# Transformer block: windowed attention, then routed experts and a shared expert

A Trainium2 kernel in raw Bass, and a series of changes to it. Each change is traced through the code, then its result is given.

Each engine runs its own program and semaphores order them all. `attention_steps` software-pipelines `NP` blocks of 256 tokens through projection, windowed attention, the second norm and routing, with each stage lagging the one before it. GpSimd then scatters token rows by `dispatch` into `slots_d`, whose rows were pre-filled by `fill_slots`. `lagged_steps` runs the `NE` = 32 experts with two buffers: slots are loaded into `xg`, multiplied in PSUM banks 2 to 7, and scattered by `scatter` into `pairs_d`, which `zero_pairs` has cleared. Last, `load_results` brings the pair results back through eight `results` slots and `combine` adds them to `x_all`, which the Scalar engine's queue stores.

## The inputs

The reference program's inputs, by name, type and shape:

~~~text
L0_attn_x: float32 [4, 1024, 128]
L0_attn_Wqkv: float32 [128, 384]
L0_attn_Wout: float32 [128, 128]
L0_ffn_group_centroids: float32 [8, 128]
L0_ffn_expert_centroids: float32 [32, 128]
L0_ffn_bias: float32 [32]
L0_ffn_wg: float32 [32, 128, 256]
L0_ffn_wu: float32 [32, 128, 256]
L0_ffn_wd: float32 [32, 256, 128]
L0_ffn_sg: float32 [128, 256]
L0_ffn_su: float32 [128, 256]
L0_ffn_sd: float32 [256, 128]
~~~

## The kernel

This version passes the check below. Parts that the changes do not touch are left out, as marked.

~~~python
from collections import namedtuple
from contextlib import ExitStack
import concourse.bass as bass
from concourse import mybir
F32 = mybir.dt.float32
F32R = mybir.dt.float32r
BF16 = mybir.dt.bfloat16
U32 = mybir.dt.uint32
ALU = mybir.AluOpType
ACT = mybir.ActivationFunctionType
AX = mybir.AxisListType
P = 128
H, DH, WIN = 16, 8, 64
HALF = DH // 2
STRIP = 64
NS = P // STRIP
NG = H // NS
NPART = 6
Q_SLOTS = ((0, 1, 3), (3, 1, 2), (5, 1, 1))
K_SLOTS = ((1, 2, 3), (0, 4, 2), (2, 1, 1))
PEN_ROW = NPART * DH
PW = 2 * P
NX = 4
NU = PW // P * H // 4
NEG = -1e30
NE, NGR, TOPG, TOPK = 32, 8, 4, 4
EPG = NE // NGR
FF = 256
EPS = 1e-5
Tile = namedtuple("Tile", "n half b")
def tile_of(half, b):
    return Tile(2 * half + b, half, b)
def constants(N, T):
# ... lines 34 to 45 left out
    fields = {
# ... lines 47 to 53 left out
        "numbers": np.tile(np.arange(NE), (P, 1)),
        "first": np.tile(np.arange(NE) * (cap // P), (P, 1)),
        "limit": np.tile((np.arange(NE) + 1) * cap, (P, 1)),
# ... lines 57 to 65 left out
def block_kernel(nc, x, w_qkv, w_out, group_c, expert_c, bias, w_g, w_u, w_d, s_g, s_u, s_d, const, out, where, cap):
    BT, T, D = x.shape
    N = BT * T
    NT = N // P
    NP = N // PW
    NSLOT = NE * cap
    ST = cap // P
    ROW = D + 2
    OOB = float(1 << 20)
    QK_SCALE = float(DH) ** -0.5
    CH = cap // 2
    TAB = where["cos"][0]
    NM = N // 512
    DRAIN = 3
    EARLY = 6
    NR = 16
    CSTEPS = 2
    GROUPS = ((0, 2), (2, 4), (4, 12), (12, 20), (20, 28), (28, 32))
    def group_of(n):
        return [g for g, (first, last) in enumerate(GROUPS) if first <= 2 * n < last][0]
    NB = 3
    NZERO = 8
    FILL_ROWS = (0, 64, 112, P)
    NFILL = 4
    assert all(n * ST >= PW * k for k, n in enumerate(FILL_ROWS[:3])) and cap <= 3 * PW
    assert D == P and cap % P == 0 and NT % 2 == 0 and H * DH == D and T % PW == 0 and T // PW == NX
    x_v = x.rearrange("b (t p) d -> p (b t) d", p=P)
    out_v = out.rearrange("b (t p) d -> p (b t) d", p=P)
    slots_d = nc.dram_tensor("expert_slots", [NSLOT, ROW], F32, kind="Internal").ap()
    pairs_d = nc.dram_tensor("pair_results", [N * TOPK, D], F32, kind="Internal").ap()
    q_d = nc.dram_tensor("rotated_queries", [NP, NPART, DH, NS, NG * PW], BF16, kind="Internal").ap()
    k_d = nc.dram_tensor("rotated_keys", [NP, NPART, DH, NS, NG * (WIN + PW)], BF16, kind="Internal").ap()
    slots_v = slots_d.rearrange("(e p j) c -> e p (j c)", p=P, j=ST)
    pairs_v = pairs_d.rearrange("(p t k) d -> t p (k d)", p=P, k=TOPK)
    with ExitStack() as ctx:
        def sb(name, shape, dt=F32, stack=None):
            return (stack or ctx).enter_context(nc.sbuf_tensor(name, shape, dt))
        def sem(name):
            return ctx.enter_context(nc.semaphore(name))
        bank_pairs = [ctx.enter_context(nc.psum_tensor(f"banks{i}", [P, 2, 512], F32)) for i in range(4)]
# ... lines 106 to 110 left out
        def field(name):
            at, n = where[name]
            return cst[:, at:at + n]
# ... lines 114 to 180 left out
        sidx = sb("sidx", [P, NB, 2, TOPK], U32)
        sgw = sb("sgw", [P, FF])
        suw = sb("suw", [P, FF])
        sdw = sb("sdw", [P, 2, D])
        wgu = sb("wgu", [P, 2, 2, FF])
        wdn = sb("wdn", [P, 2, 2, D])
        fill = sb("fill", [P, ST, ROW])
        zero = sb("zero", [P, TOPK * D])
        xg = sb("xg", [P, 2, ST, ROW])
        ypair = sb("ypair", [P, 2, ST, 2])
        yidx = sb("yidx", [P, 2, ST], U32)
        with ExitStack() as attention_only:
            qS = sb("qS", [P, NX, NG, PW], BF16, attention_only)
            kS = sb("kS", [P, NX, NG, WIN + PW], BF16, attention_only)
            pt = sb("pt", [P, NU, 512], F32, attention_only)
            vals = sb("vals", [P, 2, 2, 2, H, 32], F32, attention_only)
        wgu_parts = sb("wgu_parts", [P, 2, 2, 2, FF], F32R)
# ... lines 198 to 204 left out
        zeroed cent_sum cent_len cent_unit centT_done centT_evac casts pick_cast fills swapped strip_fill strip_pen key_lead
        st1_done mv1_done ve1_ready n_pow off1_ready xn_ready xnT_done xnT_evac proj_done rope_c rope_s rope_sum split_hi split_rest split_mid split_lo
        qk_written v_done v_evac v_prev vals_zero p1_scores p1_reduced negm mT_done mT_evac
        p2_scores exp_done pv_done pv_evac pvT_done recip onorm oT_done oT_evac wout_done x1_ready ln2 powers_set w_pow off2_ready unit_ready xf_ready xf_copied
        xfT_done xfT_evac router_done sc_ready route gate_exp gate_done marks_added sel_ready acc_ready pos_done
        pos_read slots slot_ready sh_gu sh_act sh_mul sh_down sh_added
        xgT_done xgT_hi xgT_lo wgu_hi wgu_lo gu_done h_act h_mul down_done y_evac ypair_ready yidx_ready half_sum comb_step stored""".split()
        S = namedtuple("Semaphores", names)(*[sem(n) for n in names])
        strips = [sem(f"strips{b}") for b in range(NX)]
        filled = [sem(f"filled{b}") for b in range(len(FILL_ROWS) - 1)]
        dispatched = [sem(f"dispatched{b}") for b in range(NB)]
        wgu_arrived = [sem(f"wgu_arrived{b}") for b in range(2)]
        wdn_arrived = [sem(f"wdn_arrived{b}") for b in range(2)]
# ... lines 218 to 220 left out
        def wait(eng, s, value):
            if not (isinstance(value, int) and value < 1):
                eng.wait_ge(s, value)
        def hold(eng):
            eng.nop(nofuse=True)
        def attention_steps(step):
            for tau in range(-1, NP + 6):
                step(*[tau - k if 0 <= tau - k < NP else None for k in (-1, 0, 2, 3, 4, 5, 6)])
        def lagged_steps(eng, step, count, ahead):
            FIRST = 3
            LAST = FIRST + (count - 1 - FIRST) // 2 * 2
            lags = range(-1 if ahead else 0, 2)
            def straight(n):
                step(*[tile_of((n - k) // 2, (n - k) % 2) if 0 <= n - k < count else None for k in lags])
            for n in range(-1 if ahead else 0, FIRST):
                straight(n)
            with eng.Fori(0, (LAST - FIRST) // 2) as i:
                for c in range(2):
                    step(*[tile_of(i + (FIRST + c - k) // 2, (FIRST + c - k) % 2) for k in lags])
            for n in range(LAST, count + 1):
                straight(n)
        block = ctx.enter_context(nc.Block())
        @block.sync
        def _(sp):
            sp.dma_start(x_all[:, 0:4, :], x_v[:, 0:4, :]).then_inc(S.x_first, 16)
            sp.dma_start(cst[:, :], const[:, 0:TAB]).then_inc(S.const_loaded, 16)
            sp.dma_start(x_all[:, 4:12, :], x_v[:, 4:12, :]).then_inc(S.x_next, 16)
            sp.dma_start(tabs[:, :, :], const[:, TAB:TAB + 2 * T].rearrange("p (w t) -> p w t", w=2))\
              .then_inc(S.tab_loaded, 16)
            sp.wait_ge(S.wqkv_loaded, 16)
            sp.dma_start(x_all[:, 12:NT, :], x_v[:, 12:NT, :]).then_inc(S.x_loaded, 16)
            def load_wgu(e, c):
                sp.dma_start(wgu[:, c, 0], w_g[e]).then_inc(wgu_arrived[c], 16)
                sp.dma_start(wgu[:, c, 1], w_u[e]).then_inc(wgu_arrived[c], 16)
            def load_wdn(e, c):
                sp.dma_start(wdn[:, c], w_d[e].rearrange("(h p) n -> p h n", p=P)).then_inc(wdn_arrived[c], 16)
            def load_slots(e, c):
                sp.dma_start(xg[:, c].rearrange("p j c -> p (j c)"), slots_v[e]).then_inc(xg_arrived[c], 16)
            def zero_pairs():
                per = NT // NZERO
                for i in range(NZERO):
                    sp.dma_start(pairs_d.rearrange("(p t k) d -> p t (k d)", p=P, k=TOPK)[:, i * per:(i + 1) * per],
                                 zero[:, :].unsqueeze(1).broadcast_to([P, per, TOPK * D])).then_inc(S.zeroed, 16)
            def fill_slots(part, first, last):
                per = NE // NFILL
                lo, hi = FILL_ROWS[part:part + 2]
                for i in range(first, last):
                    sp.dma_start(slots_v[i * per:(i + 1) * per, lo:hi].rearrange("e p c -> p e c"),
                                 fill[lo:hi, :, :].rearrange("p j c -> p (j c)").unsqueeze(1)
                                 .broadcast_to([hi - lo, per, ST * ROW])).then_inc(filled[part], 16)
            def write_part(m, a):
                for w, (to, (first, step, count), lead) in enumerate(((q_d, Q_SLOTS[a], WIN), (k_d, K_SLOTS[a], 0))):
                    if w and a == 0:
                        sp.wait_ge(S.key_lead, m + 1)
                    rows = to[m, first:first + step * (count - 1) + 1:step].rearrange("n d s (g t) -> (d s g) n t", g=NG)
                    sp.dma_start(rows, parts[:, m % 2, a, w, lead:].unsqueeze(1)
                                 .broadcast_to([P, count, WIN + PW - lead])).then_inc(S.qk_written, 16)
            sp.wait_ge(S.fill_done, 3)
            fill_slots(0, 0, 2)
            sp.wait_ge(S.strip_fill, 2)
            for m in range(NP):
                sp.wait_ge(S.split_hi, m + 1)
                write_part(m, 0)
                sp.wait_ge(S.split_mid, m + 1)
                write_part(m, 1)
# ... lines 286 to 289 left out
                if m == 0:
                    sp.wait_ge(S.strip_pen, 1)
                for strip, given in ((qS, q_d), (kS, k_d)):
                    for s in range(NS):
                        sp.dma_start(strip[STRIP * s:STRIP * s + PEN_ROW, m % NX].rearrange("p g t -> p (g t)"),
                                     given[m, :, :, s].rearrange("r d t -> (r d) t")).then_inc(strips[m % NX], 16)
                if m < 2:
                    fill_slots(0, 2 + m, 3 + m)
                elif m < 2 * len(FILL_ROWS) - 2:
                    fill_slots(m // 2, m % 2 * 2, m % 2 * 2 + 2)
                if m == NX:
                    sp.dma_start(sgw[:, :], s_g).then_inc(S.w_loaded, 16)
                    sp.dma_start(suw[:, :], s_u).then_inc(S.w_loaded, 16)
                    sp.dma_start(sdw[:, :, :], s_d.rearrange("(c p) n -> p c n", c=2)).then_inc(S.w_loaded, 16)
                    for e in range(2):
                        load_wgu(e, e)
                        load_wdn(e, e)
            sp.wait_ge(S.zero_done, 1)
            zero_pairs()
            for b in range(NB):
                sp.wait_ge(dispatched[b], 16 * 2 * TOPK * len(range(b, NP, NB)))
            for e in range(2):
                load_slots(e, e)
            def reload(e, c):
                sp.wait_ge(S.xgT_done, 2 * (e - 1))
                sp.wait_ge(S.ypair_ready, e - 1)
                load_slots(e, c)
                sp.wait_ge(S.wgu_lo, e - 1)
                load_wgu(e, c)
            def reload_down(e, c):
                sp.wait_ge(S.down_done, e - 1)
                load_wdn(e, c)
            reload(2, 0)
# ... lines 323 to 329 left out
            for b in range(2):
                sp.wait_ge(y_sent[b], 16 * ST * (NE // 2))
            sp.wait_ge(S.zeroed, 16 * NZERO)
            pairs_in = pairs_d.rearrange("(p t k) d -> p t (k d)", p=P, k=TOPK)
            def load_results(q):
                c = q % (NR // 2)
                sp.dma_start(results[c].rearrange("p t k d -> p (t k d)"),
                             pairs_in[:, 2 * q:2 * q + 2, :].rearrange("p t c -> p (t c)")).then_inc(r_arrived[c], 16)
            for q in range(NR // 2):
                load_results(q)
            for q in range(NR // 2, NT // 2):
                sp.wait_ge(S.comb_step, CSTEPS * (q - NR // 2 + 1))
                load_results(q)
        @block.gpsimd
        def _(pool):
            g = nc.gpsimd
            g.memset(mhalf[:, :], -0.5).then_inc(S.cent_len, 1)
            g.memset(powers[:, 0], -0.5).then_inc(S.powers_set, 1)
            g.memset(powers[:, 1], 0.5).then_inc(S.powers_set, 1)
            g.memset(powers[:, 2], -0.5).then_inc(S.powers_set, 1)
            g.memset(fill[:, :, 0:D], 0.0).then_inc(S.fill_done, 1)
            g.memset(fill[:, :, D:D + 1], OOB).then_inc(S.fill_done, 1)
            g.memset(fill[:, :, D + 1:ROW], 0.0).then_inc(S.fill_done, 1)
            g.memset(qS[:, :, :, :].rearrange("p x g t -> p (x g t)").bitcast(F32), 1.0019378662109375).then_inc(S.strip_fill, 1)
            def first_power(group):
                first, last = GROUPS[group]
                pool.wait_ge(S.ve1_ready, group + 1)
                pool.wait_ge(S.cent_len, 1)
                g.tensor_tensor(pn[:, first:last], ve1[:, first:last], mhalf[:, 0:last - first], ALU.pow).then_inc(S.n_pow, 1)
            first_power(0)
            first_power(1)
# ... lines 361 to 364 left out
            g.memset(kS[:, :, :, :].rearrange("p x g t -> p (x g t)").bitcast(F32), 0.0).then_inc(S.strip_fill, 1)
            g.memset(zero[:, :], 0.0).then_inc(S.zero_done, 1)
            g.memset(xT_all[:, 0:WIN], 0.0).then_inc(S.fills, 1)
            g.memset(mp[:, :, :, :], 0.0).then_inc(S.fills, 1)
            pool.wait_ge(S.vals_zero, 1)
            g.memset(vals[:, :, :, :, :, DH:DH + 1], 1.0).then_inc(S.fills, 1)
            def step(n, f, p, s, w, r, z):
                y = z - 1 if z is not None and 0 < z and z - 1 + 4 < NP else None
                def dispatch(m, j, k):
                    g.indirect_dma_start(
                        out=slots_d, out_offset=bass.IndirectOffsetOnAxis(ap=sidx[:, m % NB, j, k:k + 1], axis=0),
                        in_=xfe[:, m % NB, j, k, :], in_offset=None, bounds_check=NSLOT - 1,
                        oob_is_err=False).then_inc(dispatched[m % NB], 16)
                def paced(maxima_done):
                    if p is not None:
                        pool.wait_ge(S.p1_reduced, NU * p + maxima_done)
                        hold(pool)
# ... lines 382 to 385 left out
                def marked():
                    pool.wait_ge(S.route, 16 * r + 16)
                    wait(pool, S.pos_done, r)
                    if r == 0:
                        pool.wait_ge(S.casts, 6)
                    g.tensor_tensor(oh2[:, :, :, :], oh[:, :, 0:2], oh[:, :, 2:TOPK], ALU.add).then_inc(S.marks_added, 1)
                    pool.wait_ge(S.marks_added, 2 * r + 1)
                    m = marks[:, r % 2]
                    g.tensor_tensor(m[:, 1:3], oh2[:, :, 0], oh2[:, :, 1], ALU.add).then_inc(S.sel_ready, 1)
                    pool.wait_ge(S.sel_ready, r + 1)
                    wait(pool, S.acc_ready, r)
                    g.tensor_tensor(sum2[:, :], m[:, 1], m[:, 2], ALU.add).then_inc(S.marks_added, 1)
                    pool.wait_ge(S.marks_added, 2 * r + 2)
                    g.tensor_tensor(marks[:, 1 - r % 2, 0], m[:, 0], sum2[:, :], ALU.add).then_inc(S.acc_ready, 1)
                def ready(m):
                    if m < len(FILL_ROWS) - 1:
                        pool.wait_ge(filled[m], 16 * NFILL)
                    pool.wait_ge(S.xf_copied, m + 1)
                    pool.wait_ge(S.xf_ready, 2 * m + 2)
                    pool.wait_ge(S.gate_done, 2 * m + 2)
                    pool.wait_ge(S.slot_ready, m + 1)
                    hold(pool)
                def behind(signal, value):
                    pool.wait_ge(signal, value)
                    hold(pool)
                def lengths_raised():
                    pool.wait_ge(S.ln2, 6 * w + 6)
                    if w == 0:
                        pool.wait_ge(S.powers_set, 3)
                    wait(pool, S.xf_ready, 2 * (w - 1))
                    wait(pool, S.unit_ready, w - 1)
                    g.tensor_tensor(pout[:, w % 2], pin[:, :, :], powers[:, :, :], ALU.pow).then_inc(S.w_pow, 1)
# ... lines 418 to 475 left out
                if z is not None:
                    dispatch(z, 1, 0)
                if r is not None:
                    marked()
            attention_steps(step)
            pool.wait_ge(S.zeroed, 16 * NZERO)
            def scatter(e, c, more):
                pool.wait_ge(S.yidx_ready, e + 1)
                for j in range(ST):
                    if j == 3 and more:
                        pool.wait_ge(S.h_mul, 4 * e + 8)
                    pool.wait_ge(S.y_evac, ST * e + (j + 1))
                    hold(pool)
                    g.indirect_dma_start(
                        out=pairs_d, out_offset=bass.IndirectOffsetOnAxis(ap=yidx[:, c, j:j + 1], axis=0),
                        in_=yout[:, c, j, :], in_offset=None, bounds_check=N * TOPK - 1,
                        oob_is_err=False).then_inc(y_sent[c], 16)
            with pool.Fori(0, NE // 2 - 1) as i:
                for c in range(2):
                    scatter(2 * i + c, c, True)
            scatter(NE - 2, 0, True)
            scatter(NE - 1, 1, False)
        @block.scalar
        def _(act):
            a = nc.scalar
            act.dma_start(wqkv[:, :], w_qkv).then_inc(S.wqkv_loaded, 16)
            act.dma_start(cent[0:NGR, :], group_c).then_inc(S.cent_loaded, 16)
            act.dma_start(cent[NGR:NGR + NE, :], expert_c).then_inc(S.cent_loaded, 16)
# ... lines 504 to 509 left out
            a.copy(vals[:, :, :, :, :, :].rearrange("p x j b h c -> p (x j b h c)"),
                   field("zero").broadcast_to([P, 2 * 2 * 2 * H * 32])).then_inc(S.vals_zero, 1)
            def shared_silu(m, halves=(0, 1)):
                for h in halves:
                    act.wait_ge(S.sh_gu, 4 * m + (2 * h + 1))
                    wait(act, S.sh_down, m - 1)
                    a.activation(sact[:, m % 2, h], bank[h][:, :], ACT.Silu).then_inc(S.sh_act, 1)
            def step(n, f, p, s, w, r, z):
                def exponentials(j, c):
                    if s is not None:
                        wait(act, S.pv_done, 2 * (s - 1) + (j + 1))
                        for st in range(NS):
                            u = 4 * j + NS * c + st
                            act.wait_ge(S.p2_scores, NU * s + (u + 1))
                            a.activation(pt[:, u], bank[2 + st][:, :], ACT.Exp, scale=QK_SCALE).then_inc(S.exp_done, 1)
                def values_out(m, j):
                    if m is not None:
                        act.wait_ge(S.pv_done, 2 * m + (j + 1))
                        wait(act, S.pvT_done, 2 * m - 1 + j)
                        a.copy(pvT[:, j], bank[6][:, :]).then_inc(S.pv_evac, 1)
                def turned_out():
                    act.wait_ge(S.xfT_done, r + 1)
                    a.copy(xfT_all[:, r * PW:(r + 1) * PW], bank[5][:, 0:PW]).then_inc(S.xfT_evac, 1)
                def middle():
                    if f is not None:
                        act.wait_ge(S.split_rest, f + 1)
                        a.copy(parts[:, f % 2, 1, :, WIN:], r1[:, :, :]).then_inc(S.split_mid, 1)
                values_out(w, 1)
                if f is not None:
                    act.wait_ge(S.xnT_done, f + 1)
                    a.copy(xT_all[:, WIN + f * PW:WIN + (f + 1) * PW], bank[5][:, 0:PW]).then_inc(S.xnT_evac, 1)
                if n is not None:
                    act.wait_ge(S.off1_ready, group_of(n) + 1)
# ... lines 543 to 595 left out
                if p is not None:
# ... lines 597 to 602 left out
                    b = p % 2
                    a.copy(vals[:, b, :, 1, :, 0:DH], new).then_inc(S.v_evac, 1)
                    a.copy(vals[WIN:P, b, :, 0, :, 0:DH], new[0:WIN]).then_inc(S.v_evac, 1)
                    a.copy(vals[0:WIN, b, 1, 0, :, 0:DH], new[WIN:P, 0]).then_inc(S.v_evac, 1)
                    if p:
                        act.wait_ge(S.v_evac, 3 * p)
                        a.copy(vals[0:WIN, b, 0, 0, :, 0:DH], vals[WIN:P, 1 - b, 1, 1, :, 0:DH]).then_inc(S.v_prev, 1)
                if s is not None:
                    middle()
                if f == 1:
                    a.copy(pick[:, :, :], field("head_rows").unsqueeze(2).broadcast_to([P, NG, P])).then_inc(S.pick_cast, 1)
                exponentials(1, 1)
                if p is not None:
                    act.wait_ge(S.mT_done, p + 1)
                    wait(act, S.p2_scores, NU * p)
                    a.copy(mT[:, :], bank[7][:, :].bitcast(BF16)[:, 0:PW]).then_inc(S.mT_evac, 1)
            attention_steps(step)
            for m in range(DRAIN, EARLY):
                shared_silu(m)
            def expert_step(en, e, ed):
                def silu(ch):
                    for h in range(2):
                        act.wait_ge(S.gu_done, 8 * e.n + (4 * ch + 2 * h + 1))
                        a.activation(hact[:, e.b, h, ch * CH:(ch + 1) * CH], bank[2 + h][:, 0:CH], ACT.Silu)\
                         .then_inc(S.h_act, 1)
                if en is not None:
                    act.wait_ge(wgu_arrived[en.b], 32 * (en.half + 1))
                    wait(act, S.gu_done, 8 * (en.n - 1))
                    a.copy(wgu_parts[:, en.b, 0], wgu[:, en.b]).then_inc(S.wgu_hi, 1)
                if e is not None:
                    wait(act, S.down_done, e.n - 1)
                    silu(0)
                if ed is not None:
                    act.wait_ge(S.down_done, ed.n + 1)
                    wait(act, y_sent[ed.b], 16 * ST * ed.half)
                    act.wait_ge(S.ypair_ready, ed.n + 1)
                    hold(act)
                    for j in range(ST):
                        a.activation(yout[:, ed.b, j], bank[6 + j // 4][:, j % 4 * D:(j % 4 + 1) * D], ACT.Copy,
                                     scale=ypair[:, ed.b, j, 1:2]).then_inc(S.y_evac, 1)
                if e is not None:
                    silu(1)
            lagged_steps(act, expert_step, NE, True)
            for m in range(EARLY, NM):
                shared_silu(m)
            with act.Fori(0, NT // 2) as i:
                act.wait_ge(S.comb_step, CSTEPS * (i + 1))
                act.dma_start(out_v[:, bass.ds(2 * i, 2), :], x_all[:, bass.ds(2 * i, 2), :]).then_inc(S.stored, 16)
            act.wait_ge(S.stored, 16 * NT // 2)
        @block.tensor
        def _(pe):
            mm = nc.tensor.matmul
            pe.wait_ge(S.const_loaded, 16)
            pe.wait_ge(S.wqkv_loaded, 16)
            def shared_gate_up(m, halves=(0, 1)):
# ... lines 658 to 662 left out
                for h in halves:
                    cols = slice(h * P, (h + 1) * P)
                    wait(pe, S.sh_act, 2 * m + (h - 1) if m else 0)
                    mm(bank[h][:, :], sgw[:, cols], xfT_all[:, m * 512:(m + 1) * 512], start=True, stop=True).then_inc(S.sh_gu, 1)
                    wait(pe, S.sh_mul, 2 * m + (h - 1) if m else 0)
                    mm(bank[2 + h][:, :], suw[:, cols], xfT_all[:, m * 512:(m + 1) * 512], start=True, stop=True)\
                      .then_inc(S.sh_gu, 1)
            def shared_down(m):
                pe.wait_ge(S.sh_mul, 2 * m + 2)
                if m == 0:
                    pe.wait_ge(S.onorm, NP)
                if m == 1:
                    pe.wait_ge(S.x1_ready, NP)
                wait(pe, S.sh_added, m - 1)
                for j in range(4):
                    for h in range(2):
                        last = mm(bank[6 + m % 2][:, j * D:(j + 1) * D], sact[:, m % 2, h, j * P:(j + 1) * P], sdw[:, h, :],
                                  start=(h == 0), stop=(h == 1))
                last.then_inc(S.sh_down, 1)
# ... lines 682 to 756 left out
                def norm_turned():
                    pe.wait_ge(S.xn_ready, 2 * f + 2)
                    if z is not None:
                        pe.wait_ge(S.sc_ready, z + 1)
                    wait(pe, S.rope_s, f)
                    for j in range(2):
                        last = nc.tensor.transpose(bank[5][:, j * P:(j + 1) * P], xn[:, j], ident)
                    last.then_inc(S.xnT_done, 1)
# ... lines 765 to 795 left out
                def routed():
                    pe.wait_ge(S.xfT_evac, r + 1)
                    for j in range(2):
                        at = PW + j * (NGR + NE)
                        last = mm(bank[5][:, at:at + NGR + NE], xfT_all[:, r * PW + j * P:r * PW + (j + 1) * P],
                                  centT[:, :], start=True, stop=True)
                    last.then_inc(S.router_done, 1)
# ... lines 803 to 912 left out
            pe.wait_ge(S.sh_mul, 2 * EARLY)
            pe.wait_ge(S.sh_added, EARLY)
            pe.wait_ge(S.pos_read, NP)
            pe.wait_ge(S.sc_ready, NP)
            def expert_step(en, e, ed):
                def gate_up(ch):
                    for h in range(2):
                        for w in range(2):
                            wait(pe, (S.h_act, S.h_mul)[w],
                                 4 * e.n + (2 * ch + h - 1) if not isinstance(e.n, int) or e.n else 2 * ch + h - 1)
                            for wp, xp in ((0, 0), (0, 1), (1, 0)):
                                last = mm(bank[2 + 2 * w + h][:, 0:CH],
                                          wgu_parts[:, e.b, wp, w, h * P:(h + 1) * P],
                                          xgT_parts[:, e.b, xp, ch * CH:(ch + 1) * CH],
                                          start=(wp + xp == 0), stop=(wp == 1))
                            last.then_inc(S.gu_done, 1)
                if en is not None:
                    pe.wait_ge(xg_arrived[en.b], 16 * (en.half + 1))
                    wait(pe, S.xgT_lo, 2 * en.n)
                    for j in range(ST):
                        tt = nc.tensor.transpose(bank[j // 4][:, j % 4 * P:(j % 4 + 1) * P], xg[:, en.b, j, 0:D],
                                                 ident[:, :])
                        if j == 3 or j == ST - 1:
                            tt.then_inc(S.xgT_done, 1)
                if e is not None:
                    pe.wait_ge(S.wgu_hi, e.n + 1)
                    pe.wait_ge(S.wgu_lo, e.n + 1)
                    pe.wait_ge(S.xgT_lo, 2 * e.n + 2)
                    gate_up(0)
                if ed is not None:
                    pe.wait_ge(wdn_arrived[ed.b], 16 * (ed.half + 1))
                    pe.wait_ge(S.h_mul, 4 * ed.n + 4)
                    wait(pe, S.y_evac, ST * ed.n)
                    for j in range(ST):
                        for h in range(2):
                            last = mm(bank[6 + j // 4][:, j % 4 * D:(j % 4 + 1) * D],
                                      hact[:, ed.b, h, j * P:(j + 1) * P], wdn[:, ed.b, h, :],
                                      start=(h == 0), stop=(h == 1))
                    last.then_inc(S.down_done, 1)
                if e is not None:
                    gate_up(1)
            lagged_steps(pe, expert_step, NE, True)
            pe.wait_ge(S.h_act, 4 * NE)
            pe.wait_ge(S.h_mul, 4 * NE)
            pe.wait_ge(S.y_evac, ST * NE)
            for m in range(EARLY, NM):
                shared_gate_up(m)
                if m > EARLY:
                    shared_down(m - 1)
            shared_down(NM - 1)
        @block.vector
        def _(dve):
            v = nc.vector
            v.memset(ones_b[:, :], 1.0).then_inc(S.casts, 1)
            dve.wait_ge(S.wqkv_loaded, 16)
            for w in range(2):
                given = wqkv[:, w * D:(w + 1) * D].rearrange("p (g s c i) -> p c i s g", s=NS, c=2, i=HALF)
# ... lines 970 to 972 left out
                v.tensor_copy(wp[:, w].rearrange("p (d s g) -> p d s g", s=NS, g=NG),
                              wqkv[:, w * D:(w + 1) * D].rearrange("p (g s d) -> p d s g", s=NS, d=DH))\
                 .then_inc(S.swapped, 1)
            def statistics(first, last):
                for t in range(first, last):
                    v.bn_stats(st1[:, t], x_all[:, t, :]).then_inc(S.st1_done, 1)
                for t in range(first, last):
                    dve.wait_ge(S.st1_done, t + 1)
                    hold(dve)
                    v.bn_aggr(mv1[:, t], st1[:, t]).then_inc(S.mv1_done, 1)
            def variances(group):
                first, last = GROUPS[group]
                dve.wait_ge(S.mv1_done, last)
                v.tensor_scalar(ve1[:, first:last], mv1[:, first:last, 1], EPS, None, ALU.add).then_inc(S.ve1_ready, 1)
            def offsets(group):
                first, last = GROUPS[group]
                dve.wait_ge(S.n_pow, group + 1)
                v.scalar_tensor_tensor(off1[:, first:last], mv1[:, first:last, 0], -1.0, pn[:, first:last], ALU.mult, ALU.mult)\
                 .then_inc(S.off1_ready, 1)
# ... lines 992 to 997 left out
            def shared_product(m, halves=(0, 1)):
                for h in halves:
                    dve.wait_ge(S.sh_act, 2 * m + (h + 1))
                    dve.wait_ge(S.sh_gu, 4 * m + (2 * h + 2))
                    v.tensor_tensor(sact[:, m % 2, h], sact[:, m % 2, h], bank[2 + h][:, :], ALU.mult).then_inc(S.sh_mul, 1)
            def shared_add(m):
                dve.wait_ge(S.sh_down, m + 1)
                xs = x_all[:, 4 * m:4 * m + 4, :]
                v.tensor_tensor(xs, xs, bank[6 + m % 2][:, :].rearrange("p (t d) -> p t d", d=D), ALU.add)\
                 .then_inc(S.sh_added, 1)
            def step(n, f, p, s, w, r, z):
                row = lambda t: x_all[:, t, :]
                by_group = lambda ap: ap.rearrange("p j (g e) -> p j g e", g=NGR)
                by_head = lambda bk: bk[:, :].rearrange("p (h d) -> p h d", h=H)
                def maxima(j, c):
                    dve.wait_ge(S.p1_scores, NU * p + 4 * j + NS * (c + 1))
                    v.tensor_reduce(mx[:, j, :, 4 * c:4 * c + 4], bank_pairs[0][:, :, :].rearrange("p s (c j) -> p s c j", c=4),
                                    AX.X, ALU.max).then_inc(S.p1_reduced, NS)
# ... lines 1016 to 1053 left out
                def rest():
                    dve.wait_ge(S.split_hi, f + 1)
                    wait(dve, S.split_mid, f)
                    v.tensor_tensor(r1[:, :, :], rr[:, :, :], parts[:, f % 2, 0, :, WIN:], ALU.subtract).then_inc(S.split_rest, 1)
                def low():
                    dve.wait_ge(S.split_mid, f + 1)
                    wait(dve, S.qk_written, 16 * 6 * (f - 1))
                    v.tensor_tensor(parts[:, f % 2, 2, :, WIN:], r1[:, :, :], parts[:, f % 2, 1, :, WIN:], ALU.subtract).then_inc(S.split_lo, 1)
# ... lines 1062 to 1069 left out
                def add_attention():
                    dve.wait_ge(S.wout_done, w + 1)
                    xs = x_all[:, 2 * w:2 * w + 2, :]
                    v.tensor_tensor(xs, xs, bank[7][:, PW:2 * PW].rearrange("p (j d) -> p j d", j=2), ALU.add)\
                     .then_inc(S.x1_ready, 1)
# ... lines 1075 to 1083 left out
                def lengths():
                    var = mv2[:, w % 2, :, 1]
                    dve.wait_ge(S.ln2, 6 * w + 4)
                    wait(dve, S.w_pow, w)
                    v.tensor_scalar(pin[:, 0:2], var.unsqueeze(1).broadcast_to([P, 2, 2]), EPS, None, ALU.add).then_inc(S.ln2, 1)
                    v.tensor_scalar(pin[:, 2], var, float(D), 1e-24 * EPS, ALU.mult, ALU.max).then_inc(S.ln2, 1)
                def second_norm():
                    dve.wait_ge(S.w_pow, r + 1)
                    wait(dve, S.xf_ready, 2 * r)
                    v.scalar_tensor_tensor(off2[:, :], mv2[:, r % 2, :, 0], -1.0, pout[:, r % 2, 0], ALU.mult, ALU.mult)\
                     .then_inc(S.off2_ready, 1)
                    v.tensor_tensor(unit[:, :], pout[:, r % 2, 1], pout[:, r % 2, 2], ALU.mult).then_inc(S.unit_ready, 1)
# ... lines 1096 to 1143 left out
                def mark():
                    dve.wait_ge(S.route, 16 * r + 14)
                    wait(dve, S.acc_ready, r)
                    v.tensor_tensor(oh[:, :, :, :], numbers.unsqueeze(1).unsqueeze(1).broadcast_to([P, 2, TOPK, NE]),
                                    ei8[:, :, 0:TOPK].unsqueeze(3).broadcast_to([P, 2, TOPK, NE]), ALU.is_equal)\
                     .then_inc(S.route, 1)
# ... lines 1150 to 1165 left out
                def gates():
                    dve.wait_ge(S.gate_exp, 2 * z + 2)
                    v.reciprocal(exr[:, :], exs[:, :]).then_inc(S.gate_done, 1)
                    dve.wait_ge(S.gate_done, 2 * z + 1)
                    v.tensor_tensor(xfe[:, z % NB, :, :, D + 1], ex4[:, :, :],
                                    exr[:, :].unsqueeze(2).broadcast_to([P, 2, TOPK]), ALU.mult).then_inc(S.gate_done, 1)
                def at(m, operation, *args):
                    if m is not None:
                        operation(*args)
# ... lines 1175 to 1220 left out
                if f == 0:
                    dve.wait_ge(S.const_loaded, 16)
                    for copy in (v.tensor_copy(ident_b[:, :], ident),
# ... lines 1224 to 1226 left out
                                 v.tensor_copy(marks[:, 0, 0], field("first"))):
                        copy.then_inc(S.casts, 1)
                    dve.wait_ge(S.cent_len, 3)
                    v.tensor_scalar(cent_sq[:, :], cent[:, :], cent_n[:, 2:3], None, ALU.mult).then_inc(S.cent_unit, 1)
                    dve.wait_ge(S.centT_done, 1)
                    v.tensor_copy(centT[:, :], bank[0][:, 0:NGR + NE]).then_inc(S.centT_evac, 1)
                    dve.wait_ge(S.strip_fill, 2)
                    v.tensor_copy(kS[:, 0, :, 0:WIN], field("pen").unsqueeze(2).broadcast_to([P, NG, WIN])).then_inc(S.strip_pen, 1)
            attention_steps(step)
            for m in range(DRAIN, EARLY):
                shared_product(m)
                shared_add(m - 1)
            shared_add(EARLY - 1)
            def combine(q):
                c = q % (NR // 2)
                dve.wait_ge(r_arrived[c], 16 * (q // (NR // 2) + 1))
                if q == 0:
                    dve.wait_ge(S.sh_added, NM)
                two = results[c]
                v.tensor_tensor(two[:, :, 0:2], two[:, :, 0:2], two[:, :, 2:TOPK], ALU.add).then_inc(S.half_sum, 1)
                xp = x_all[:, 2 * q:2 * q + 2, :]
                for k in range(2):
                    dve.wait_ge(S.half_sum, q + 1)
                    if k:
                        dve.wait_ge(S.comb_step, CSTEPS * q + 1)
                    v.tensor_tensor(xp, xp, two[:, :, k], ALU.add).then_inc(S.comb_step, 1)
            def expert_step(en, e, ed):
                def times_up(ch):
                    for h in range(2):
                        dve.wait_ge(S.h_act, 4 * e.n + (2 * ch + h + 1))
                        dve.wait_ge(S.gu_done, 8 * e.n + (4 * ch + 2 * h + 2))
                        hs = hact[:, e.b, h, ch * CH:(ch + 1) * CH]
                        v.tensor_tensor(hs, hs, bank[4 + h][:, 0:CH], ALU.mult).then_inc(S.h_mul, 1)
                if ed is not None:
                    dve.wait_ge(S.ypair_ready, ed.n + 1)
                    wait(dve, y_sent[ed.b], 16 * ST * ed.half)
                    v.tensor_copy(yidx[:, ed.b], ypair[:, ed.b, :, 0]).then_inc(S.yidx_ready, 1)
                if en is not None:
                    dve.wait_ge(xg_arrived[en.b], 16 * (en.half + 1))
                    wait(dve, S.gu_done, 8 * (en.n - 1))
                    hi, lo = xgT_parts[:, en.b, 0], xgT_parts[:, en.b, 1]
                    halves = ((bank[0], 0, 4 * P), (bank[1], 4 * P, cap))
                    for q, (bk, at, to) in enumerate(halves):
                        dve.wait_ge(S.xgT_done, 2 * en.n + (q + 1))
                        v.tensor_copy(hi[:, at:to], bk[:, 0:to - at]).then_inc(S.xgT_hi, 1)
                    for q, (bk, at, to) in enumerate(halves):
                        dve.wait_ge(S.xgT_hi, 2 * en.n + (q + 1))
                        v.tensor_tensor(lo[:, at:to], bk[:, 0:to - at], hi[:, at:to].bitcast(F32), ALU.subtract)\
                         .then_inc(S.xgT_lo, 1)
                if e is not None:
                    times_up(0)
                if en is not None:
                    dve.wait_ge(S.wgu_hi, en.n + 1)
                    v.tensor_tensor(wgu_parts[:, en.b, 1], wgu[:, en.b], wgu_parts[:, en.b, 0].bitcast(F32),
                                    ALU.subtract).then_inc(S.wgu_lo, 1)
                if e is not None:
                    times_up(1)
                if en is not None:
                    wait(dve, S.yidx_ready, en.n - 1)
                    wait(dve, S.y_evac, ST * (en.n - 1))
                    v.tensor_copy(ypair[:, en.b], xg[:, en.b, :, D:ROW]).then_inc(S.ypair_ready, 1)
            lagged_steps(dve, expert_step, NE, True)
            for m in range(EARLY, NM):
                shared_product(m)
                if m > EARLY:
                    shared_add(m - 1)
            shared_add(NM - 1)
            for q in range(NT // 2):
                combine(q)
_INS = ["L0_attn_x", "L0_attn_Wqkv", "L0_attn_Wout", "L0_ffn_group_centroids", "L0_ffn_expert_centroids",
        "L0_ffn_bias", "L0_ffn_wg", "L0_ffn_wu", "L0_ffn_wd", "L0_ffn_sg", "L0_ffn_su", "L0_ffn_sd"]
def kernel(**inputs):
    import numpy as _np
    import concourse.bacc as _bacc
    from concourse import mybir as _mybir
    from concourse.bass_utils import run_bass_kernel_spmd as _run
    nc = _bacc.Bacc("TRN2", target_bir_lowering=False, num_devices=1)
    arrays, args = {}, []
    for name in _INS:
        a = _np.ascontiguousarray(inputs[name])
        arrays[f"in_{name}_dram"] = a
        args.append(nc.dram_tensor(f"in_{name}_dram", a.shape, _mybir.dt.from_np(a.dtype), kind="ExternalInput").ap())
    shape = inputs["L0_attn_x"].shape
    const, where, cap = constants(shape[0] * shape[1], shape[1])
    arrays["constants_dram"] = const
    args.append(nc.dram_tensor("constants_dram", const.shape, _mybir.dt.float32, kind="ExternalInput").ap())
    args.append(nc.dram_tensor("out_0_dram", shape, _mybir.dt.float32, kind="ExternalOutput").ap())
    block_kernel(nc, *args, where, cap)
    r = _run(nc, [arrays], core_ids=[0])
    return r.results[0]["out_0_dram"]
~~~

## The check

Each version is built for the chip and then run in the instruction-level simulator with its race detector on. The run must end, and the outputs must be finite and agree with the reference within bounds. A version can fail by a data race (a PSUM bank conflict among them), a semaphore race, a deadlock, NaN or inf, wrong values, a read of memory that it has not written, or a refusal by the build. The simulator fills memory that was never written with NaN and refuses most reads of bytes that still belong to an earlier tile.

## Change 1, to the kernel above

~~~diff
--- before.py
+++ after.py
@@ -85,9 +85,10 @@
         return [g for g, (first, last) in enumerate(GROUPS) if first <= 2 * n < last][0]
     NB = 3
     NZERO = 8
-    FILL_ROWS = (0, 64, 112, P)
+    FILL_ROWS = (0, 64, P)
     NFILL = 4
-    assert all(n * ST >= PW * k for k, n in enumerate(FILL_ROWS[:3])) and cap <= 3 * PW
+    FIRST_FILLS = 2
+    assert FILL_ROWS[1] * ST >= PW
     assert D == P and cap % P == 0 and NT % 2 == 0 and H * DH == D and T % PW == 0 and T // PW == NX
     x_v = x.rearrange("b (t p) d -> p (b t) d", p=P)
     out_v = out.rearrange("b (t p) d -> p (b t) d", p=P)
@@ -184,7 +185,6 @@
         sdw = sb("sdw", [P, 2, D])
         wgu = sb("wgu", [P, 2, 2, FF])
         wdn = sb("wdn", [P, 2, 2, D])
-        fill = sb("fill", [P, ST, ROW])
         zero = sb("zero", [P, TOPK * D])
         xg = sb("xg", [P, 2, ST, ROW])
         ypair = sb("ypair", [P, 2, ST, 2])
@@ -256,18 +256,17 @@
                 sp.dma_start(wdn[:, c], w_d[e].rearrange("(h p) n -> p h n", p=P)).then_inc(wdn_arrived[c], 16)
             def load_slots(e, c):
                 sp.dma_start(xg[:, c].rearrange("p j c -> p (j c)"), slots_v[e]).then_inc(xg_arrived[c], 16)
-            def zero_pairs():
+            def zero_pairs(i):
                 per = NT // NZERO
-                for i in range(NZERO):
-                    sp.dma_start(pairs_d.rearrange("(p t k) d -> p t (k d)", p=P, k=TOPK)[:, i * per:(i + 1) * per],
-                                 zero[:, :].unsqueeze(1).broadcast_to([P, per, TOPK * D])).then_inc(S.zeroed, 16)
-            def fill_slots(part, first, last):
+                sp.dma_start(pairs_d.rearrange("(p t k) d -> p t (k d)", p=P, k=TOPK)[:, i * per:(i + 1) * per],
+                             zero[:, :].unsqueeze(1).broadcast_to([P, per, TOPK * D])).then_inc(S.zeroed, 16)
+            def fill_slots(piece):
+                part, i = piece // NFILL, piece % NFILL
                 per = NE // NFILL
                 lo, hi = FILL_ROWS[part:part + 2]
-                for i in range(first, last):
-                    sp.dma_start(slots_v[i * per:(i + 1) * per, lo:hi].rearrange("e p c -> p e c"),
-                                 fill[lo:hi, :, :].rearrange("p j c -> p (j c)").unsqueeze(1)
-                                 .broadcast_to([hi - lo, per, ST * ROW])).then_inc(filled[part], 16)
+                rows = slots_v[i * per:(i + 1) * per, lo:hi].rearrange("e (q r) c -> q e (r c)", r=2)
+                sp.dma_start(rows, xg[0:(hi - lo) // 2, :, :, :].rearrange("p r j c -> p (r j c)").unsqueeze(1)
+                             .broadcast_to([(hi - lo) // 2, per, 2 * ST * ROW])).then_inc(filled[part], 16)
             def write_part(m, a):
                 for w, (to, (first, step, count), lead) in enumerate(((q_d, Q_SLOTS[a], WIN), (k_d, K_SLOTS[a], 0))):
                     if w and a == 0:
@@ -276,7 +275,8 @@
                     sp.dma_start(rows, parts[:, m % 2, a, w, lead:].unsqueeze(1)
                                  .broadcast_to([P, count, WIN + PW - lead])).then_inc(S.qk_written, 16)
             sp.wait_ge(S.fill_done, 3)
-            fill_slots(0, 0, 2)
+            for piece in range(FIRST_FILLS):
+                fill_slots(piece)
             sp.wait_ge(S.strip_fill, 2)
             for m in range(NP):
                 sp.wait_ge(S.split_hi, m + 1)
@@ -293,10 +293,12 @@
                     for s in range(NS):
                         sp.dma_start(strip[STRIP * s:STRIP * s + PEN_ROW, m % NX].rearrange("p g t -> p (g t)"),
                                      given[m, :, :, s].rearrange("r d t -> (r d) t")).then_inc(strips[m % NX], 16)
-                if m < 2:
-                    fill_slots(0, 2 + m, 3 + m)
-                elif m < 2 * len(FILL_ROWS) - 2:
-                    fill_slots(m // 2, m % 2 * 2, m % 2 * 2 + 2)
+                if FIRST_FILLS + m < 2 * NFILL:
+                    fill_slots(FIRST_FILLS + m)
+                elif FIRST_FILLS + m < 2 * NFILL + NZERO:
+                    if FIRST_FILLS + m == 2 * NFILL:
+                        sp.wait_ge(S.zero_done, 1)
+                    zero_pairs(FIRST_FILLS + m - 2 * NFILL)
                 if m == NX:
                     sp.dma_start(sgw[:, :], s_g).then_inc(S.w_loaded, 16)
                     sp.dma_start(suw[:, :], s_u).then_inc(S.w_loaded, 16)
@@ -304,8 +306,6 @@
                     for e in range(2):
                         load_wgu(e, e)
                         load_wdn(e, e)
-            sp.wait_ge(S.zero_done, 1)
-            zero_pairs()
             for b in range(NB):
                 sp.wait_ge(dispatched[b], 16 * 2 * TOPK * len(range(b, NP, NB)))
             for e in range(2):
@@ -347,9 +347,9 @@
             g.memset(powers[:, 0], -0.5).then_inc(S.powers_set, 1)
             g.memset(powers[:, 1], 0.5).then_inc(S.powers_set, 1)
             g.memset(powers[:, 2], -0.5).then_inc(S.powers_set, 1)
-            g.memset(fill[:, :, 0:D], 0.0).then_inc(S.fill_done, 1)
-            g.memset(fill[:, :, D:D + 1], OOB).then_inc(S.fill_done, 1)
-            g.memset(fill[:, :, D + 1:ROW], 0.0).then_inc(S.fill_done, 1)
+            g.memset(xg[:, :, :, 0:D], 0.0).then_inc(S.fill_done, 1)
+            g.memset(xg[:, :, :, D:D + 1], OOB).then_inc(S.fill_done, 1)
+            g.memset(xg[:, :, :, D + 1:ROW], 0.0).then_inc(S.fill_done, 1)
             g.memset(qS[:, :, :, :].rearrange("p x g t -> p (x g t)").bitcast(F32), 1.0019378662109375).then_inc(S.strip_fill, 1)
             def first_power(group):
                 first, last = GROUPS[group]
~~~

The change drops the `fill` buffer and uses `xg` as the source of the slot fills, splits the fills into two row parts, and issues all fills but the first two, and `zero_pairs`, piece by piece inside the `NP` loop. Two things are to be checked: whether every fill DMA has finished reading `xg` before `load_slots` overwrites it, and whether each `dispatch` writes only rows whose `filled` part was awaited in `ready`.

Every `fill_slots(piece)` reads `xg[0:32]` after `sp.wait_ge(S.fill_done, 3)`, so after the three memsets of `xg`. Pieces 0 and 1 precede the loop, and pieces 2 to 7 go out in passes `m` = 0 to 5. Each of the two `filled` semaphores gets 4 × 16 = 64, which `ready(0)` and `ready(1)` await. `load_slots` stands behind the waits on the full `dispatched` counts, and the dispatches of block 1 and later stand behind both `ready` waits. The Trainium skill's page on DMA says a full count means all data landed, so all eight reads of `xg` are over.

`slots_v` puts `ST` slots in a row. The old assertion already needed `ST` of at least 5, so 64 rows hold 320 or more slots per expert. The counts in `marks` start from `field("first")`, and block 0 has `PW` = 256 tokens, so its rows lie in part 0. From block 1 on, both parts, rows 0 to 127, have been awaited.

`GROUPS` ends at tile 32, so `NP` is 16, and `zero_pairs` runs in passes 6 to 13 and gives `S.zeroed` its 8 × 16 = 128.

Verdict: it passes the check.

Result: the version passed the check.

## Change 2, on top of change 1

~~~diff
--- before.py
+++ after.py
@@ -80,6 +80,9 @@
     EARLY = 6
     NR = 16
     CSTEPS = 2
+    SUMS = NT // 2
+    PE_SUMS = tuple(range(2, SUMS, 3))
+    DVE_SUMS = tuple(q for q in range(SUMS) if q not in PE_SUMS)
     GROUPS = ((0, 2), (2, 4), (4, 12), (12, 20), (20, 28), (28, 32))
     def group_of(n):
         return [g for g, (first, last) in enumerate(GROUPS) if first <= 2 * n < last][0]
@@ -208,7 +211,7 @@
         p2_scores exp_done pv_done pv_evac pvT_done recip onorm oT_done oT_evac wout_done x1_ready ln2 powers_set w_pow off2_ready unit_ready xf_ready xf_copied
         xfT_done xfT_evac router_done sc_ready route gate_exp gate_done marks_added sel_ready acc_ready pos_done
         pos_read slots slot_ready sh_gu sh_act sh_mul sh_down sh_added
-        xgT_done xgT_hi xgT_lo wgu_hi wgu_lo gu_done h_act h_mul down_done y_evac ypair_ready yidx_ready half_sum comb_step stored""".split()
+        xgT_done xgT_hi xgT_lo wgu_hi wgu_lo gu_done h_act h_mul down_done y_evac ypair_ready yidx_ready half_sum comb_step sum_done sum_out stored""".split()
         S = namedtuple("Semaphores", names)(*[sem(n) for n in names])
         strips = [sem(f"strips{b}") for b in range(NX)]
         filled = [sem(f"filled{b}") for b in range(len(FILL_ROWS) - 1)]
@@ -338,7 +341,11 @@
             for q in range(NR // 2):
                 load_results(q)
             for q in range(NR // 2, NT // 2):
-                sp.wait_ge(S.comb_step, CSTEPS * (q - NR // 2 + 1))
+                freed = q - NR // 2
+                if freed in PE_SUMS:
+                    sp.wait_ge(S.sum_done, PE_SUMS.index(freed) + 1)
+                else:
+                    sp.wait_ge(S.comb_step, CSTEPS * (DVE_SUMS.index(freed) + 1))
                 load_results(q)
         @block.gpsimd
         def _(pool):
@@ -645,10 +652,17 @@
             lagged_steps(act, expert_step, NE, True)
             for m in range(EARLY, NM):
                 shared_silu(m)
-            with act.Fori(0, NT // 2) as i:
-                act.wait_ge(S.comb_step, CSTEPS * (i + 1))
-                act.dma_start(out_v[:, bass.ds(2 * i, 2), :], x_all[:, bass.ds(2 * i, 2), :]).then_inc(S.stored, 16)
-            act.wait_ge(S.stored, 16 * NT // 2)
+            for q in range(SUMS):
+                xp = x_all[:, 2 * q:2 * q + 2, :]
+                if q in PE_SUMS:
+                    i = PE_SUMS.index(q)
+                    act.wait_ge(S.sum_done, i + 1)
+                    a.copy(xp, bank[4 + i % 2][:, 0:2 * D].rearrange("p (t d) -> p t d", t=2)).then_inc(S.sum_out, 1)
+                    act.wait_ge(S.sum_out, i + 1)
+                else:
+                    act.wait_ge(S.comb_step, CSTEPS * (DVE_SUMS.index(q) + 1))
+                act.dma_start(out_v[:, 2 * q:2 * q + 2, :], xp).then_inc(S.stored, 16)
+            act.wait_ge(S.stored, 16 * SUMS)
         @block.tensor
         def _(pe):
             mm = nc.tensor.matmul
@@ -960,6 +974,16 @@
                 if m > EARLY:
                     shared_down(m - 1)
             shared_down(NM - 1)
+            pe.wait_ge(S.sh_added, NM)
+            for i, q in enumerate(PE_SUMS):
+                c = q % (NR // 2)
+                pe.wait_ge(r_arrived[c], 16 * (q // (NR // 2) + 1))
+                wait(pe, S.sum_out, i - 1)
+                to = bank[4 + i % 2][:, 0:2 * D].rearrange("p (t d) -> p t d", t=2)
+                mm(to, ident, x_all[:, 2 * q:2 * q + 2, :], start=True, stop=False)
+                for k in range(TOPK):
+                    last = mm(to, ident, results[c][:, :, k], start=False, stop=(k == TOPK - 1))
+                last.then_inc(S.sum_done, 1)
         @block.vector
         def _(dve):
             v = nc.vector
@@ -1237,7 +1261,7 @@
                 shared_product(m)
                 shared_add(m - 1)
             shared_add(EARLY - 1)
-            def combine(q):
+            def combine(i, q):
                 c = q % (NR // 2)
                 dve.wait_ge(r_arrived[c], 16 * (q // (NR // 2) + 1))
                 if q == 0:
@@ -1246,9 +1270,9 @@
                 v.tensor_tensor(two[:, :, 0:2], two[:, :, 0:2], two[:, :, 2:TOPK], ALU.add).then_inc(S.half_sum, 1)
                 xp = x_all[:, 2 * q:2 * q + 2, :]
                 for k in range(2):
-                    dve.wait_ge(S.half_sum, q + 1)
+                    dve.wait_ge(S.half_sum, i + 1)
                     if k:
-                        dve.wait_ge(S.comb_step, CSTEPS * q + 1)
+                        dve.wait_ge(S.comb_step, CSTEPS * i + 1)
                     v.tensor_tensor(xp, xp, two[:, :, k], ALU.add).then_inc(S.comb_step, 1)
             def expert_step(en, e, ed):
                 def times_up(ch):
@@ -1291,8 +1315,8 @@
                 if m > EARLY:
                     shared_add(m - 1)
             shared_add(NM - 1)
-            for q in range(NT // 2):
-                combine(q)
+            for i, q in enumerate(DVE_SUMS):
+                combine(i, q)
 _INS = ["L0_attn_x", "L0_attn_Wqkv", "L0_attn_Wout", "L0_ffn_group_centroids", "L0_ffn_expert_centroids",
         "L0_ffn_bias", "L0_ffn_wg", "L0_ffn_wu", "L0_ffn_wd", "L0_ffn_sg", "L0_ffn_su", "L0_ffn_sd"]
 def kernel(**inputs):
~~~

The change moves every third final sum from the Vector engine to accumulating identity matmuls in `bank[4 + i % 2]`, which the Scalar engine copies into `x_all` before storing. Two things are to be checked: whether `load_results` refills each `results` slot only after its actual reader has signalled `sum_done` or `comb_step`, and whether each matmul group starts only once earlier users of its bank have finished.

`PE_SUMS` is 2, 5, 8, 11, 14 and `DVE_SUMS` holds the other eleven. `load_results(q)` for `q` = 8 to 15 refills the slot of sum `q - 8`. For freed sums 2 and 5 it waits for `sum_done` 1 and 2, raised by the last of five matmuls that read `x_all` and `results`. The Trainium skill's TensorE page states that matmuls finish in program order, so all five have read. For 0, 1, 3, 4, 6, 7 it waits for `comb_step` 2 to 12, two per Vector sum in list order, each raised by the adds that read the slot.

Banks 4 and 5 were last written by the experts' up products. The Tensor engine passes `pe.wait_ge(S.h_mul, 4 * NE)` before its closing shared loop, whose printed products use banks 0 to 3, 6 and 7. Within the new groups, `wait(pe, S.sum_out, i - 1)` lets group `i` start only after the copy of group `i - 2`, the bank's previous user.

`pe.wait_ge(S.sh_added, NM)` makes the `x_all` rows final before they are read, and each store follows `sum_out` or the matching `comb_step`.

Verdict: it passes the check.

Result: the version passed the check.

## Change 3, to the kernel above

~~~diff
--- before.py
+++ after.py
@@ -304,8 +304,6 @@
                     for e in range(2):
                         load_wgu(e, e)
                         load_wdn(e, e)
-            sp.wait_ge(S.zero_done, 1)
-            zero_pairs()
             for b in range(NB):
                 sp.wait_ge(dispatched[b], 16 * 2 * TOPK * len(range(b, NP, NB)))
             for e in range(2):
~~~

The change removes the wait on `S.zero_done` and the only call of `zero_pairs` from the sync engine's program. Two things are to be checked: whether `S.zeroed` still reaches the `16 * NZERO` that the GpSimd and sync programs wait for, and whether every row of `pairs_d` that `load_results` reads has been written beforehand.

`S.zeroed` has one increment, `.then_inc(S.zeroed, 16)` inside `zero_pairs`, and the removed line was its only call. The count stays 0. After `attention_steps(step)`, GpSimd meets `pool.wait_ge(S.zeroed, 16 * NZERO)`, which asks for 8 × 16 = 128, and every `scatter` stands behind it. So no `y_sent` semaphore ever rises.

The expert loops then run dry. `wait(dve, y_sent[ed.b], 16 * ST * ed.half)` is skipped for experts 0 and 1, whose `half` is 0. For expert 2 it asks for `16 * ST` of `y_sent[0]`, so the Vector engine stops in step 3 with `h_mul` at 12 and `ypair_ready` at 4. The Scalar engine has the same wait before it evacuates expert 2. The Tensor engine stops in `gate_up(1)` of expert 3, which needs `h_mul` 13, and the sync engine's `reload` starves on `ypair_ready`.

Rows of `pairs_d` that no `yidx` names would also stay unwritten. That is not reached, because `load_results` follows the sync engine's own wait on `S.zeroed`. Every engine is parked on a chain that ends at a count nobody raises.

Verdict: it deadlocks.

Result: the version deadlocked.

~~~text
DeadlockException: Deadlock detected!
simulate(): machine quiescent with 12 timeline(s) still parked — deadlock:
  The program has branches, so an instruction said to be still to come may never run.
  Core 0: PL is stuck at I-1322 (RegisterMove, just after kernel.py:372): zeroed (Sem111) is 0 and must be >= 128. Nothing found on this core adds to it.
  Core 0: DVE is stuck at I-10389 (TensorCopy, kernel.py:1261): y_sent0 (Sem218) is 0 and must be >= 80. PL I-1339 (DMACopy, kernel.py:487) would add 16, but comes 6 instructions after I-1322, where PL is stuck; 9 more instructions would add to it.
  Core 0: PE is stuck at I-8179 (Matmult, kernel.py:922): h_mul (Sem194) is 12 and must be >= 13. DVE I-10428 (TensorTensor, kernel.py:1257) would add 1, but comes 11 instructions after I-10389, where DVE is stuck; 11 more instructions would add to it.
[cut]
~~~

## Change 4, on top of change 2

~~~diff
--- before.py
+++ after.py
@@ -191,6 +191,7 @@
         zero = sb("zero", [P, TOPK * D])
         xg = sb("xg", [P, 2, ST, ROW])
         ypair = sb("ypair", [P, 2, ST, 2])
+        ysend = sb("ysend", [P, 2, ST, 2])
         yidx = sb("yidx", [P, 2, ST], U32)
         with ExitStack() as attention_only:
             qS = sb("qS", [P, NX, NG, PW], BF16, attention_only)
@@ -211,7 +212,7 @@
         p2_scores exp_done pv_done pv_evac pvT_done recip onorm oT_done oT_evac wout_done x1_ready ln2 powers_set w_pow off2_ready unit_ready xf_ready xf_copied
         xfT_done xfT_evac router_done sc_ready route gate_exp gate_done marks_added sel_ready acc_ready pos_done
         pos_read slots slot_ready sh_gu sh_act sh_mul sh_down sh_added
-        xgT_done xgT_hi xgT_lo wgu_hi wgu_lo gu_done h_act h_mul down_done y_evac ypair_ready yidx_ready half_sum comb_step sum_done sum_out stored""".split()
+        xgT_done xgT_hi xgT_lo wgu_hi wgu_lo gu_done h_act h_mul down_done y_evac ypair_ready ysend_ready yidx_ready half_sum comb_step sum_done sum_out stored""".split()
         S = namedtuple("Semaphores", names)(*[sem(n) for n in names])
         strips = [sem(f"strips{b}") for b in range(NX)]
         filled = [sem(f"filled{b}") for b in range(len(FILL_ROWS) - 1)]
@@ -486,22 +487,36 @@
                     marked()
             attention_steps(step)
             pool.wait_ge(S.zeroed, 16 * NZERO)
-            def scatter(e, c, more):
+            def scatter(e, c, half, more, products):
+                if more:
+                    pool.wait_ge(S.ypair_ready, e + 2)
+                    wait(pool, S.yidx_ready, e)
+                    wait(pool, S.y_evac, ST * e)
+                    hold(pool)
+                    g.tensor_copy(ysend[:, 1 - c], ypair[:, 1 - c]).then_inc(S.ysend_ready, 1)
+                pool.wait_ge(S.h_mul, 4 * products - 2)
+                pool.wait_ge(S.ysend_ready, e + 1)
+                wait(pool, y_sent[c], 16 * ST * half)
+                hold(pool)
+                g.tensor_copy(yidx[:, c], ysend[:, c, :, 0]).then_inc(S.yidx_ready, 1)
                 pool.wait_ge(S.yidx_ready, e + 1)
+                pool.wait_ge(S.y_evac, ST * (e + 1))
+                pool.wait_ge(S.gu_done, 8 * products)
+                hold(pool)
                 for j in range(ST):
-                    if j == 3 and more:
-                        pool.wait_ge(S.h_mul, 4 * e + 8)
-                    pool.wait_ge(S.y_evac, ST * e + (j + 1))
-                    hold(pool)
                     g.indirect_dma_start(
                         out=pairs_d, out_offset=bass.IndirectOffsetOnAxis(ap=yidx[:, c, j:j + 1], axis=0),
                         in_=yout[:, c, j, :], in_offset=None, bounds_check=N * TOPK - 1,
                         oob_is_err=False).then_inc(y_sent[c], 16)
-            with pool.Fori(0, NE // 2 - 1) as i:
+            pool.wait_ge(S.ypair_ready, 1)
+            g.tensor_copy(ysend[:, 0], ypair[:, 0]).then_inc(S.ysend_ready, 1)
+            for e in range(2):
+                scatter(e, e, 0, True, e + 3)
+            with pool.Fori(0, NE // 2 - 2) as i:
                 for c in range(2):
-                    scatter(2 * i + c, c, True)
-            scatter(NE - 2, 0, True)
-            scatter(NE - 1, 1, False)
+                    scatter(2 * i + (c + 2), c, i + 1, True, 2 * i + (c + 5))
+            scatter(NE - 2, 0, NE // 2 - 1, True, NE)
+            scatter(NE - 1, 1, NE // 2 - 1, False, NE)
         @block.scalar
         def _(act):
             a = nc.scalar
@@ -639,16 +654,15 @@
                 if e is not None:
                     wait(act, S.down_done, e.n - 1)
                     silu(0)
+                    silu(1)
                 if ed is not None:
                     act.wait_ge(S.down_done, ed.n + 1)
                     wait(act, y_sent[ed.b], 16 * ST * ed.half)
-                    act.wait_ge(S.ypair_ready, ed.n + 1)
+                    act.wait_ge(S.ysend_ready, ed.n + 1)
                     hold(act)
                     for j in range(ST):
                         a.activation(yout[:, ed.b, j], bank[6 + j // 4][:, j % 4 * D:(j % 4 + 1) * D], ACT.Copy,
-                                     scale=ypair[:, ed.b, j, 1:2]).then_inc(S.y_evac, 1)
-                if e is not None:
-                    silu(1)
+                                     scale=ysend[:, ed.b, j, 1:2]).then_inc(S.y_evac, 1)
             lagged_steps(act, expert_step, NE, True)
             for m in range(EARLY, NM):
                 shared_silu(m)
@@ -1281,10 +1295,6 @@
                         dve.wait_ge(S.gu_done, 8 * e.n + (4 * ch + 2 * h + 2))
                         hs = hact[:, e.b, h, ch * CH:(ch + 1) * CH]
                         v.tensor_tensor(hs, hs, bank[4 + h][:, 0:CH], ALU.mult).then_inc(S.h_mul, 1)
-                if ed is not None:
-                    dve.wait_ge(S.ypair_ready, ed.n + 1)
-                    wait(dve, y_sent[ed.b], 16 * ST * ed.half)
-                    v.tensor_copy(yidx[:, ed.b], ypair[:, ed.b, :, 0]).then_inc(S.yidx_ready, 1)
                 if en is not None:
                     dve.wait_ge(xg_arrived[en.b], 16 * (en.half + 1))
                     wait(dve, S.gu_done, 8 * (en.n - 1))
@@ -1306,8 +1316,7 @@
                 if e is not None:
                     times_up(1)
                 if en is not None:
-                    wait(dve, S.yidx_ready, en.n - 1)
-                    wait(dve, S.y_evac, ST * (en.n - 1))
+                    wait(dve, S.ysend_ready, en.n - 1)
                     v.tensor_copy(ypair[:, en.b], xg[:, en.b, :, D:ROW]).then_inc(S.ypair_ready, 1)
             lagged_steps(dve, expert_step, NE, True)
             for m in range(EARLY, NM):
~~~

The change adds a `ysend` copy of `ypair`, moves the `yidx` conversion to GpSimd, delays the scatters behind later gate-up products, and runs `silu(1)` before the `yout` evacuation. Two things are to be checked: whether the waits on `ysend_ready`, `y_sent`, `y_evac`, `h_mul` and `gu_done` form no cycle, and whether `ypair`, `ysend` and `yidx` slots are rewritten only after their last readers finish.

`scatter` for expert `e` waits for `ypair_ready` `e + 2` (all but the last), then `h_mul` `4 * products - 2` and `gu_done` `8 * products`, with `products` = `e + 3` up to 32. That needs the Vector engine through `times_up(0)` of expert `e + 2` and the Tensor engine through its `gate_up(1)`. On the way the Vector engine ends step `e + 1`, needing `ysend_ready` `e + 1`, and the Scalar engine evacuates expert `e`, needing the same count and the `y_sent` of expert `e - 2`. The front copy of `scatter` for `e - 1` raises `ysend_ready` to `e + 1`. Every wait therefore leads to an earlier scatter, and no circle closes. `silu(0)` and `silu(1)` each run once, so `h_act` rises by four.

`ypair[:, en.b]` is rewritten after `ysend_ready` `en.n - 1`, when expert `en.n - 2` has been copied, and that copy is its only reader. `ysend[:, 1 - c]` held expert `e - 1`; `yidx_ready` `e` and `y_evac` `ST * e` show that the conversion and the scale reads are done. `yidx[:, c]` waits for `16 * ST * half`, all scatters of that slot's earlier experts.

Verdict: it passes the check.

Result: the version passed the check.
